# A change to a kernel

A Trainium2 kernel in raw Bass. Each change is traced through the code before it is run; then its result is given, and at the end why.

## The inputs

From the reference program:

~~~python
kernel_name = 'mk_flamingo_gated_d2_seqx_r4_65e72b'
~~~

The reference program's inputs, by name, type and shape:

~~~text
x: float32 [16, 256, 256]
ctx_1024: float32 [16, 256, 256]
g_xattn: float32 [2]
g_ffn: float32 [2]
L0_ffn_w_gate: float32 [704, 256]
L0_ffn_w_up: float32 [704, 256]
L0_ffn_w_down: float32 [256, 704]
L1_ffn_w_fc: float32 [1024, 256]
L1_ffn_b_fc: float32 [1024]
L1_ffn_w_proj: float32 [256, 1024]
L1_ffn_b_proj: float32 [256]
~~~

## The kernel

This version passes the check below. Parts that the changes do not touch are left out, as marked.

~~~python
from contextlib import ExitStack
import numpy as np
import concourse.bass as bass
from concourse import mybir
F32 = mybir.dt.float32
F32R = mybir.dt.float32r
BF16 = mybir.dt.bfloat16
I32 = mybir.dt.int32
U16 = mybir.dt.uint16
ALU = mybir.AluOpType
ACT = mybir.ActivationFunctionType
X = mybir.AxisListType.X
P = 128
B, T, D = 16, 256, 256
C = T // P
KD = D // P
I0 = 704
HALF = I0 // 2
I1 = 1024
# ... lines 20 to 22 left out
KH1 = I1 // P
NH = 16
HD = D // NH
# ... lines 26 to 37 left out
        self.j, self.par = j, par
        self.i = j * 2 + par
    def shifted(self, n):
        q, par = divmod(self.par + n, 2)
        other = Batch(self.j + q if q else self.j, par)
        if isinstance(other.i, int) and not 0 <= other.i < B:
            return None
        return other
    def count(self, each, k):
        return self.j * (2 * each) + (self.par * each + k)
def upto(steps, b, name):
    return b.count(len(steps), steps.index(name) + 1)
# ... lines 50 to 60 left out
def build(nc, x, ctx_1024, g_xattn, g_ffn, w_gate_up, w_down, w_fc, b_fc, w_proj, b_proj,
# ... lines 62 to 64 left out
    out_v = out.rearrange("(b c p) d -> b p c d", c=C, p=P)
    with ExitStack() as keep:
        def sb(name, shape, dt, scope=keep, side="left"):
            return scope.enter_context(nc.sbuf_tensor(name, shape, dt, side=side))
        xres = sb("xres", [P, B * C, D], F32)
        ctx = sb("ctx", [P, B * C, D], F32)
        gates = sb("gates", [P, 4], F32)
# ... lines 72 to 74 left out
        w_proj_t = sb("w_proj_t", [P, KH1, D], BF16)
        bias3 = sb("bias3", [P, I1 + D], BF16)
        ones3 = sb("ones3", [P, P], BF16)
# ... lines 78 to 80 left out
        def tiles(t, b):
            return t[:, bass.ds(b.i * C, C), :]
# ... lines 83 to 103 left out
V_HID1 = ["amax", "pow2", "magic"]
# ... lines 105 to 117 left out
def build_main(nc, load, loaded, out_v, g_xattn, g_ffn, w_gate_up, w_down, w_fc, b_fc, w_proj, b_proj, ident, decay,
               rope_cos, rope_sin, alibi, xres, ctx, gates, idf, idb, neg_half, f_eps,
               w1h, w1l, w2t, dec, w_fc_t, w_proj_t, bias3, ones3, tiles, free_layer0_weights):
    with ExitStack() as keep:
# ... lines 122 to 128 left out
        def sem(name):
            return keep.enter_context(nc.semaphore(name))
# ... lines 131 to 206 left out
        w3_raw = low("w3_raw", [P, I1 // P * D], F32)
        rope_set.close()
        left.close()
        F_NB, F_NBH = C * D // QB1, C * I1 // QB1
        w4_raw = low("w4_raw", [P, C * I1], F32)
        w3_codes = low("w3_codes", [P, I1 // P * D], BF16)
        w4_codes = low("w4_codes", [P, C * I1], BF16)
        left.close()
        f_hup = low("f_hup", [P, C * I1], F32)
        f_ht = low("f_ht", [P, 2, C, KH1, P], BF16)
        f_h = low("f_h", [P, 2, C * I1], F32)
        f_hcode = low("f_hcode", [P, 2, C, I1], BF16)
# ... lines 219 to 227 left out
        f_y = high("f_y", [P, 2, C, D], F32)
        f_hmag = high("f_hmag", [P, 2, F_NBH], F32)
# ... lines 230 to 249 left out
        f_ps_fc = [psum(f"f_ps_fc{c}", [P, 2, 512]) for c in range(C)]
# ... lines 251 to 271 left out
        f_hmax = f_small[:, 128:128 + F_NBH]
        v_xln, v_mix, v_yln, v_out = sem("v_xln"), sem("v_mix"), sem("v_yln"), sem("x2_ready")
        g_const, g_ln_step, g_ln = sem("g_ln_constants"), sem("g_ln_step"), sem("g_ln")
        v_yscale, v_yround, v_low = sem("v_yscale"), sem("v_yround"), sem("v_yt_low")
        v_mul, v_hscale, v_hround = sem("v_mul"), sem("v_hscale"), sem("v_hround")
        g_xsum, g_ys, g_yq, g_hs, g_hq = (sem(f"g_{n}") for n in ("xsum", "ys", "yq", "hs", "hq"))
        a_sq, a_xn, a_yn, a_yt = sem("a_sq"), sem("a_xnorm"), sem("a_ynorm"), sem("a_yt_high")
        a_ymag, a_hmag = sem("a_ymag"), sem("a_hmag")
        a_ht_first = sem("a_first_hidden_part")
        a_silu, a_ht = sem("a_silu"), sem("a_ht")
        t_r, t_yt, t_gu, t_ht, t_o = sem("t_r"), sem("t_yt"), sem("t_gu"), sem("t_ht"), sem("t_o")
        alone = sem("waits_alone")
        gates_loaded, const_loaded, bias_loaded = sem("gates_loaded"), sem("const_loaded"), sem("bias_loaded")
        gates_ready, idb_ready, g_laid = sem("gates_ready"), sem("idb_ready"), sem("g_constants_laid")
        bias_part, bias_rest, bias_placed = sem("bias_part"), sem("bias_rest"), sem("bias_placed")
        w_loaded = [sem(f"{name}_loaded") for name, _ in W_PARTS]
        v_w = [sem(f"{name}_steps") for name, _ in W_PARTS]
        a_wmag = [sem(f"{name}_magnitude") for name, _ in W_PARTS]
        t_w1, a_w1, v_w1low, t_w2, a_w2 = (sem(n) for n in ("t_w1", "w1_high_ready", "w1_low_ready", "t_w2", "w2_ready"))
        w34_loaded = [sem(f"w{n}_loaded") for n in (3, 4)]
        v_w34, g_w34_up, g_w34, t_w34, a_w34 = (sem(n) for n in ("v_w34", "w34_up", "w34_codes_ready", "t_w34", "w3_ready"))
        v_w4 = sem("w4_ready")
        w1_turns = [(kc, n0) for kc in range(KD) for n0 in (0, 4)] + [(kc, 8) for kc in range(KD)]
        def w1_span(k):
            kc, n0 = w1_turns[k]
            return kc, slice(n0 * P, min(n0 + 4, 2 * I0 // P) * P)
# ... lines 298 to 304 left out
        last = Batch(B // 2 - 1, 1)
        a_tables, a_bias_split = sem("tables_loaded"), sem("bias_split")
        a_laid = [sem("even_stack_laid_out"), sem("odd_stack_laid_out")]
        a_v_aug_laid = sem("v_aug_laid_out")
        a_v_qk, a_g_qk, a_v_max, a_v_out = sem("v_qk"), sem("g_qk"), sem("v_max"), sem("a_v_out")
        a_t_t, a_t_m, a_t_s, a_t_pv, a_t_out, a_t_mt = (sem(f"a_{n}") for n in ("t_t", "t_m", "t_s", "t_pv", "t_out", "t_mt"))
        a_v, a_t, a_exp, a_pv, a_mt = (sem(f"a_{n}") for n in ("a_v", "a_t", "a_exp", "a_pv", "a_mt"))
        a_max_row = [sem("even_max_rows"), sem("odd_max_rows")]
        a_alone = sem("a_waits_alone")
        f_v_ln, f_g_rstd, f_v_shift, f_a_norm = sem("f_v_ln"), sem("f_rstd_ready"), sem("f_shift_ready"), sem("f_normed")
        f_v_in, f_g_up, f_v_code = sem("f_v_in"), sem("f_xup_ready"), sem("f_xcode_ready")
# ... lines 316 to 321 stand in the diff
        f_a_stats, f_g_var = sem("f_a_stats"), sem("f_g_var")
        def f_blocks(t):
            return t.rearrange("p (q e) -> p q e", e=QB1)
        def f_spread(t, n):
            return t.unsqueeze(2).to_broadcast([P, n, QB1])
        last = Batch(B // 2 - 1, 1)
        lead = [Batch(n // 2, n % 2) for n in range(FFN_AHEAD)]
        def v_qk_steps(b):
            return V_QK if b.shifted(-1) else V_QK_FIRST
# ... lines 331 to 336 left out
        def _(sp):
            w1_v = w_gate_up.rearrange("(n p) d -> p n d", p=P)
            sp.dma_start(w_raw[WA][:, :].rearrange("p (n d) -> p n d", d=D), w1_v[:, 0:8, :]).then_inc(w_loaded[WA], 16)
            load(sp, first)
            sp.dma_start(w_raw[WB][:, :].rearrange("p (n d) -> p n d", d=D), w1_v[:, 8:, :]).then_inc(w_loaded[WB], 16)
            load(sp, second)
            sp.dma_start(w_raw[W2][:, :].rearrange("p (n d) -> p n d", d=I0),
                         w_down.rearrange("(n p) d -> p n d", p=P)).then_inc(w_loaded[W2], 16)
            sp.dma_start(a_cos[:, :], rope_cos).then_inc(a_tables, 16)
            sp.dma_start(a_sin[:, :], rope_sin).then_inc(a_tables, 16)
            sp.dma_start(a_bias[:, :], alibi).then_inc(a_tables, 16)
            def l0_load_next(b):
                if b.shifted(-2):
                    sp.wait_ge(loaded[b.par], b.j * 32)
                    load(sp, b)
            def at_place_max(b):
                sp.wait_ge(a_mt, b.count(1, 1))
                for half in range(2):
                    row = half * SLOT + R_MAX
                    sp.dma_start(a_stack_t[b.par][row:row + 1, 0, :, :].bitcast(F32),
                                 a_neg_max_t[half:NH:2, b.par, :].bitcast(F32)).then_inc(a_max_row[b.par], 16)
                if not b.shifted(-1):
                    sp.dma_start(w3_raw[:, :].rearrange("p (n d) -> p n d", d=D),
                                 w_fc.rearrange("(n p) d -> p n d", p=P)).then_inc(w34_loaded[0], 16)
                if b.shifted(1) and not b.shifted(2):
                    sp.dma_start(w4_raw[:, :].rearrange("p (n d) -> p n d", d=I1),
                                 w_proj.rearrange("(n p) d -> p n d", p=P)).then_inc(w34_loaded[1], 16)
            def ff_store(b):
# ... lines 365 to 370 stand in the diff
            over_batches(sp, l0_load_next)
            sp.wait_ge(bias_part, 3)
            sp.wait_ge(g_laid, 4)
            for part in range(3):
# ... lines 375 to 382 stand in the diff
                kc, n0 = w1_turns[k]
                part = WA if n0 < 8 else WB
                pe.wait_ge(v_w[part], len(V_W))
                if k >= 4:
                    pe.wait_ge(v_w1low, k - 3)
                for m, n in enumerate(range(n0, min(n0 + 4, 2 * I0 // P))):
                    at = (n - (0 if n0 < 8 else 8)) * D + kc * P
                    ins = nc.tensor.transpose(ps_gu[:, k % 4, m * P:(m + 1) * P], w_raw[part][:, at:at + P], idf[:, :])
                ins.then_inc(t_w1, 1)
            def turn_w2(k):
# ... lines 393 to 396 left out
                bank = (ps_ta, ps_tb)[k % 2]
                for m in range(4):
# ... lines 399 to 401 left out
                    ins = nc.tensor.transpose(bank[0:rows, m * P:(m + 1) * P], w_raw[W2][:, at:at + rows], idf[:, :])
                ins.then_inc(t_w2, 1)
            def turn_w34(k):
# ... lines 405 to 408 left out
                bank = a_ps_m[:, at].rearrange("p a t -> p (a t)").bitcast(BF16)
                for m in range(8):
                    if n == 0:
                        ins = nc.tensor.transpose(bank[:, m * P:(m + 1) * P],
                                                  w3_codes[:, m * D + at * P:m * D + (at + 1) * P], idb[:, :])
                    else:
                        col = (m % 2) * I1 + (4 * at + m // 2) * P
                        ins = nc.tensor.transpose(bank[:, m * P:(m + 1) * P], w4_codes[:, col:col + P], idb[:, :])
                ins.then_inc(t_w34, 1)
# ... lines 418 to 427 left out
            def l0_turn_input(b):
# ... lines 429 to 431 left out
                elif not b.shifted(-2):
                    pe.wait_ge(v_low, b.shifted(-1).count(1, 1))
                elif b.shifted(1):
                    pe.wait_ge(v_mix, b.shifted(1).count(1, 1))
                bank = flat(ps_r[:, :, :])
                for kc in range(KD):
                    for c in range(C):
                        ins = nc.tensor.transpose(bank[:, (kc * C + c) * P:(kc * C + c + 1) * P],
                                                  yq[:, c, kc * P:(kc + 1) * P], idf[:, :])
                ins.then_inc(t_yt, 1)
            def l0_gate_up(b):
# ... lines 443 to 446 left out
                for u in range(4):
                    c, half, slot = u // 2, u % 2, u % 2
# ... lines 449 to 453 left out
                    elif b.shifted(-1):
                        pe.wait_ge(v_mul, b.shifted(-1).count(4, u + 3))
                    for which in range(2):
                        at = which * I0 + half * HALF
                        cols = slice(at, at + HALF)
                        into = ps_gu[:, 2 * slot + which, 0:HALF]
                        for kc in range(KD):
                            nc.tensor.matmul(into, yth[:, kc, c, :], w1h[:, kc, cols], start=kc == 0, stop=False)
                            nc.tensor.matmul(into, yth[:, kc, c, :], w1l[:, kc, cols], start=False, stop=False)
                            ins = nc.tensor.matmul(into, ytl[:, kc, c, :], w1h[:, kc, cols], start=False, stop=kc == KD - 1)
                    ins.then_inc(t_gu, 1)
            def l0_turn_hidden(b, g):
# ... lines 466 to 472 left out
                elif b.shifted(-1):
                    pe.wait_ge(a_ht, b.shifted(-1).count(4, g + 3))
                bank = (ps_ta, ps_tb)[g % 2]
                for n in range(KH0 // 2):
                    k = first_k + n
                    rows = P if k < KH0 - 1 else LAST0
                    ins = nc.tensor.transpose(bank[0:rows, n * P:(n + 1) * P],
                                              hq[:, c * I0 + k * P:c * I0 + k * P + rows], idf[:, :])
                ins.then_inc(t_ht, 1)
            def l0_down(b, g):
# ... lines 483 to 489 left out
                for n in range(KH0 // 2):
# ... lines 491 to 494 left out
                    ins = nc.tensor.matmul(ps_o[:, c, :], hqt[0:rows, g, n, :], w2t[0:rows, k, :],
                                           start=k == 0, stop=k == KH0 - 1)
                ins.then_inc(t_o, 1)
# ... lines 498 to 518 left out
            def at_turn(b, g):
                if g == 0:
                    pe.wait_ge(a_g_qk, upto(g_qk_steps(b), b, "q_lo"))
                if g >= 2:
                    pe.wait_ge(a_t, b.count(TG, g - 1))
                elif b.shifted(-1) and g == 0:
                    pe.wait_ge(a_v_max, b.shifted(-1).count(MU, M_LAST_IN_T + 1))
                elif b.shifted(-2):
                    pe.wait_ge(a_exp, b.shifted(-2).count(SU, U_LAST_IN_T + 1))
                which = g % 2
                for n in range(2):
                    pair = 2 * (g // 2) + n
                    for c in range(C):
                        ins = nc.tensor.transpose(
                            a_ps_t[:, g % 2, (n * C + c) * P:(n * C + c + 1) * P],
                            a_stack[:, b.par, which, c, 2 * pair:2 * pair + 2, :].rearrange("p h s -> p (h s)"), idf[:, :])
                ins.then_inc(a_t_t, 1)
            def at_scores_for_max(b, m):
                quad, c, half = m // 4, m // 2 % 2, m % 2
                rows = slice(half * SLOT, (half + 1) * SLOT)
# ... lines 539 to 541 left out
                elif m == 1:
                    pe.wait_ge(a_t, b.count(TG, TG - 1))
                elif m == 2 and b.shifted(-1):
                    pe.wait_ge(a_mt, b.shifted(-1).count(1, 1))
                elif b.shifted(-1):
                    pe.wait_ge(a_v_max, b.shifted(-1).count(MU, MU))
                for n in range(2):
                    pair = 2 * quad + n
                    ins = nc.tensor.matmul(max_bank(m)[:, n, :], a_stack_t[b.par][rows, 0, pair, c * P:(c + 1) * P],
                                           a_stack_t[b.par][rows, 1, pair, :], start=True, stop=True)
                ins.then_inc(a_t_m, 1)
            def at_turn_max(b):
                pe.wait_ge(a_v_max, b.count(MU, MU))
                for c in range(C):
                    ins = nc.tensor.transpose(a_ps_m[0:NH, 0, 0, c * P:(c + 1) * P], a_maxima[:, b.par, c, :], idf[:, :])
                ins.then_inc(a_t_mt, 1)
            def at_scores(b, u):
                quad, kc, half = u // 4, u // 2 % 2, u % 2
                rows = slice(half * SLOT, (half + 1) * SLOT)
# ... lines 561 to 564 left out
                elif u >= 2:
                    pe.wait_ge(a_exp, b.count(SU, last_in_score_bank(b, u) + 1))
                elif u < 2 and b.shifted(-1):
                    pe.wait_ge(a_exp, b.shifted(-1).count(SU, SU + u - 1))
                for n in range(2):
                    pair = 2 * quad + n
                    ins = nc.tensor.matmul(score_bank(b, u)[:, n, :], a_stack_t[b.par][rows, 1, pair, kc * P:(kc + 1) * P],
                                           a_stack_t[b.par][rows, 0, pair, :], start=True, stop=True)
                ins.then_inc(a_t_s, 1)
            def at_times_v(b, g):
# ... lines 575 to 578 left out
                if kc == 0:
                    if quad >= 2:
                        pe.wait_ge(a_pv, b.count(4, quad - 1))
                    elif b.shifted(-1):
                        pe.wait_ge(a_v_out, upto(V_OUT, b.shifted(-1), f"share{quad}"))
                for n in range(4):
                    ins = nc.tensor.matmul(a_ps_pv[32 * n:32 * n + 32, quad % 2, 0:T], a_v_aug[:, b.par, kc, 4 * quad + n, :],
                                           a_probs[:, (2 * g + n % 2) % 8, n // 2, :], start=kc == 0, stop=kc == 1)
                ins.then_inc(a_t_pv, 1)
            def at_turn_out(b):
                pe.wait_ge(a_pv, b.count(4, 4))
                for c in range(C):
                    for quad in range(4):
                        ins = nc.tensor.transpose(a_ps_pv[:, c, quad * P:(quad + 1) * P], a_pv_t[:, quad, c * P:(c + 1) * P],
                                                  idf[:, :])
                    ins.then_inc(a_t_out, 1)
            def at_body(b):
                nxt = b.shifted(1)
                if not nxt:
                    at_turn_max(b)
                    pe.wait_ge(a_mt, B)
# ... lines 600 to 627 left out
                if not nxt:
                    pe.wait_ge(v_w4, 2)
                    pe.wait_ge(bias_placed, 48)
                    ff_fc(lead[0], 0)
                    ff_fc(lead[0], 1)
                at_times_v(b, PG - 1)
            def ff_turn_input(b):
# ... lines 635 to 637 left out
                if b.shifted(-3):
                    pe.wait_ge(f_a_h, b.shifted(-3).count(C, 1))
                bank = f_ps_x.bitcast(BF16)
                for kc in range(KD):
                    for c in range(C):
                        ins = nc.tensor.transpose(bank[:, (kc * C + c) * P:(kc * C + c + 1) * P],
                                                  f_xcode[:, b.par, c, kc * P:(kc + 1) * P], idb[:, :])
                ins.then_inc(f_t_x, 1)
            def ff_fc(b, u):
                c, half = u // 2, u % 2
                cols = slice(half * 512, (half + 1) * 512)
                if u == 0:
                    pe.wait_ge(f_a_x, b.count(1, 1))
                if b.shifted(-1):
                    pe.wait_ge(f_a_gelu, b.shifted(-1).count(4, u + 1))
                elif u >= 2:
                    pe.wait_ge(a_exp, SU * B)
                nc.tensor.matmul(f_ps_fc[u // 2][:, u % 2, :], ones3[:, :], bias3[:, cols], start=True, stop=False)
                for kc in range(KD):
                    ins = nc.tensor.matmul(f_ps_fc[u // 2][:, u % 2, :], f_xt[:, b.par, kc, c, :], w_fc_t[:, kc, cols],
                                           start=False, stop=kc == KD - 1)
                ins.then_inc(f_t_fc, 1)
            def ff_turn_hidden(b, c):
                pe.wait_ge(f_v_hcode, b.count(C, c + 1))
                if c == 0 and b.shifted(2):
                    pe.wait_ge(f_a_x, b.shifted(2).count(1, 1))
                if c == 1 and not b.shifted(-1):
                    pe.wait_ge(a_v_out, len(V_OUT) * B)
                if b.shifted(-1):
                    pe.wait_ge(f_a_h, b.shifted(-1).count(C, c + 1))
                for k in range(KH1):
# ... lines 669 to 674 stand in the diff
                if c == 0 and not b.shifted(-1):
                    pe.wait_ge(a_v_out, len(V_OUT) * B)
                nc.tensor.matmul(f_ps_o[:, c, :], ones3[:, :], bias3[:, I1:I1 + D], start=True, stop=False)
                pe.wait_ge(f_a_h, b.count(C, c + 1))
                for k in range(KH1):
                    ins = nc.tensor.matmul(f_ps_o[:, c, :], f_ht[:, b.par, c, k, :], w_proj_t[:, k, :],
                                           start=False, stop=k == KH1 - 1)
                ins.then_inc(f_t_o, 1)
            def ff_body(b):
                prv, fwd = b.shifted(-1), b.shifted(2)
# ... lines 685 to 697 stand in the diff
                    ff_turn_input(b.shifted(3))
                ff_turn_hidden(b, 1)
            pe.wait_ge(const_loaded, 32)
            l0_decayed_sum(first)
            l0_decayed_sum(second)
            for k in range(4):
                turn_w1(k)
            l0_decayed_sum(third)
            l0_turn_input(first)
# ... lines 707 to 709 left out
            pe.wait_ge(v_mul, last.count(4, 4))
            for g in range(TG):
                at_turn(first, g)
            l0_turn_hidden(last, 0)
            l0_turn_hidden(last, 1)
            at_scores_for_max(first, 0)
            at_scores_for_max(first, 1)
            l0_down(last, 0)
            l0_turn_hidden(last, 2)
            at_scores_for_max(first, 2)
            at_scores_for_max(first, 3)
            l0_down(last, 1)
            l0_turn_hidden(last, 3)
            at_scores_for_max(first, 4)
            l0_down(last, 2)
            at_scores_for_max(first, 5)
            l0_down(last, 3)
            for m in range(6, MU):
                at_scores_for_max(first, m)
            pe.wait_ge(v_out, B)
            over_batches(pe, at_body)
            ff_fc(lead[0], 2)
            ff_fc(lead[0], 3)
            ff_turn_input(lead[1])
            for u in range(4):
                ff_fc(lead[1], u)
# ... lines 736 to 743 stand in the diff
                act.wait_ge(v_w[part], upto_w("times"))
                nc.scalar.activation(w_mag[part][:, :], w_raw[part][:, :], ACT.Abs, scale=FP4_LIFT).then_inc(a_wmag[part], 1)
            def w1_high(k):
                kc, cols = w1_span(k)
                act.wait_ge(t_w1, k + 1)
                nc.scalar.copy(w1h[:, kc, cols], ps_gu[:, k % 4, 0:cols.stop - cols.start]).then_inc(a_w1, 1)
            def w2_out(k):
                act.wait_ge(t_w2, k + 1)
                bank = (ps_ta, ps_tb)[k % 2]
                for m in range(2):
                    rows = P if 2 * k + m < KH0 - 1 else LAST0
                    ins = nc.scalar.copy(w2t[0:rows, 2 * k + m, :], bank[0:rows, m * D:(m + 1) * D])
                ins.then_inc(a_w2, 1)
# ... lines 757 to 765 left out
            def l0_square(b):
# ... lines 767 to 769 left out
                nc.scalar.activation(sq[:, b.par], tiles(ctx, b), ACT.Square).then_inc(a_sq, 1)
            def l0_x_norm(b):
# ... lines 772 to 774 left out
                for c in range(C):
                    nc.scalar.activation(xn[:, b.par, c, :], tiles(xres, b)[:, c, :], ACT.Identity,
                                         bias=shift[:, b.par, 0, c:c + 1], scale=rstd[:, b.par, 0, c:c + 1]).then_inc(a_xn, 1)
            def l0_y_norm(b):
                act.wait_ge(g_ln, b.count(1, 3))
                act.sem_inc(alone, 1)
                for c in range(C):
                    nc.scalar.activation(yn[:, b.par, c, :], tiles(xres, b)[:, c, :], ACT.Identity,
# ... lines 783 to 793 left out
            def l0_hidden_out(b, g):
# ... lines 795 to 797 left out
                bank = (ps_ta, ps_tb)[g % 2]
                if g == 0:
                    nc.scalar.copy(hqt[:, 0, 0], bank[:, 0:P]).then_inc(a_ht_first, 1)
                    nc.scalar.copy(hqt[:, 0, 1:3].rearrange("p a b -> p (a b)"), bank[:, P:3 * P]).then_inc(a_ht, 1)
                elif g % 2 == 0:
                    nc.scalar.copy(hqt[:, g].rearrange("p a b -> p (a b)"), bank[:, 0:3 * P]).then_inc(a_ht, 1)
                else:
                    nc.scalar.copy(hqt[0:LAST0, g, 2, :], bank[0:LAST0, 2 * P:3 * P])
                    nc.scalar.copy(hqt[:, g, 0:2].rearrange("p a b -> p (a b)"), bank[:, 0:2 * P]).then_inc(a_ht, 1)
            def l0_y_magic(b):
                act.wait_ge(g_ys, b.count(1, 1))
                if b.shifted(-1):
                    act.wait_ge(v_yround, upto(V_ROUND, b.shifted(-1), "codes"))
                nc.scalar.activation(ymag[:, :], ys[:, :], ACT.Abs, scale=FP4_LIFT).then_inc(a_ymag, 1)
            def l0_hidden_magic(b):
                act.wait_ge(g_hs, b.count(1, 1))
                if b.shifted(-1):
                    act.wait_ge(v_hround, upto(V_ROUND, b.shifted(-1), "codes"))
# ... lines 816 to 854 left out
            def at_v_of(b):
                if b.shifted(-2):
                    act.wait_ge(a_t_pv, b.shifted(-2).count(PG, PG))
                elif b.i == 0:
                    act.wait_ge(a_v_aug_laid, 1)
                nc.scalar.copy(a_v_aug[:, b.par, :, :, 0:HD].rearrange("p c h d -> p (c h) d"),
                               tiles(ctx, b).rearrange("p c (h d) -> p (c h) d", d=HD)).then_inc(a_v, 1)
# ... lines 862 to 868 left out
            def at_exponent(b, u):
# ... lines 870 to 872 left out
                elif b.shifted(-1):
# ... lines 874 to 949 left out
            def ff_body(b):
                fwd = b.shifted(2)
# ... lines 952 to 997 left out
            for g in range(4):
                l0_hidden_out(last, g)
# ... lines 1000 to 1010 left out
        def _(pool):
# ... lines 1012 to 1015 left out
            def w34_round(n):
                raw, codes = ((w3_raw, w3_codes), (w4_raw, w4_codes))[n]
                magic_b = f_spread(bfp[:, n, :], C * I1 // QB1)
                pool.wait_ge(v_w34, 3 * n + 3)
                nc.gpsimd.tensor_tensor(f_blocks(raw[:, :]), f_blocks(raw[:, :]), magic_b, ALU.add).then_inc(g_w34_up, 1)
                pool.wait_ge(g_w34_up, n + 1)
                nc.gpsimd.tensor_tensor(f_blocks(codes[:, :]), f_blocks(raw[:, :]), magic_b, ALU.subtract).then_inc(g_w34, 1)
            def l0_ln_step(x_b, y_b):
                ln = slice(0 if x_b else 1, 2 if y_b else 1)
                at = x_b or y_b
                step = x_b.count(1, 0) if x_b else y_b.count(1, 2)
                if x_b:
                    pool.wait_ge(v_xln, upto(V_LN, x_b, "aggr1"))
                    if x_b.shifted(-2):
                        pool.wait_ge(a_xn, x_b.shifted(-2).count(C, C))
                if y_b:
                    pool.wait_ge(v_yln, upto(V_LN, y_b, "aggr1"))
# ... lines 1033 to 1035 left out
                nc.gpsimd.tensor_tensor(var[:, ln], mv[:, p, ln, :, 1], eps[:, ln], ALU.add).then_inc(g_ln_step, 1)
# ... lines 1037 to 1039 left out
                nc.gpsimd.tensor_tensor(neg_rstd[:, ln], rstd[:, p, ln], minus_one[:, ln], ALU.mult).then_inc(g_ln_step, 1)
                pool.wait_ge(g_ln_step, 3 * step + 3)
                nc.gpsimd.tensor_tensor(shift[:, p, ln], mv[:, p, ln, :, 0], neg_rstd[:, ln], ALU.mult).then_inc(g_ln, 1)
            def l0_x_sum(b):
                pool.wait_ge(v_mix, b.count(1, 1))
                nc.gpsimd.tensor_tensor(tiles(xres, b), tiles(xres, b), mix[:, b.par], ALU.add).then_inc(g_xsum, 1)
            def l0_y_scaled(b):
                pool.wait_ge(v_yscale, upto(V_SCALE, b, "rinv"))
                if b.shifted(-1):
                    pool.wait_ge(v_yround, upto(V_ROUND, b.shifted(-1), "up"))
                nc.gpsimd.tensor_tensor(blocks(ys[:, :]), blocks(flat(yn[:, b.par])), spread(yrinv[:, b.par], NBY),
                                        ALU.mult).then_inc(g_ys, 1)
            def l0_y_quantised(b):
                pool.wait_ge(v_yround, upto(V_ROUND, b, "codes"))
                if b.shifted(-1):
                    pool.wait_ge(t_yt, b.shifted(-1).count(1, 1))
                nc.gpsimd.tensor_tensor(blocks(flat(yq[:, :, :])), blocks(ycode[:, :]), spread(yscale[:, b.par], NBY),
                                        ALU.mult).then_inc(g_yq, 1)
            def l0_hidden_scaled(b):
                pool.wait_ge(v_hscale, upto(V_SCALE, b, "rinv"))
                if b.shifted(-1):
                    pool.wait_ge(v_hround, upto(V_ROUND, b.shifted(-1), "up"))
                nc.gpsimd.tensor_tensor(blocks(hs[:, :]), blocks(h[:, :]), spread(hrinv[:, b.par], NBH), ALU.mult).then_inc(g_hs, 1)
            def l0_hidden_quantised(b):
                pool.wait_ge(v_hround, upto(V_ROUND, b, "codes"))
                if b.shifted(-1):
                    pool.wait_ge(t_ht, b.shifted(-1).count(4, 4))
                nc.gpsimd.tensor_tensor(blocks(hq[:, :]), blocks(hcode[:, :]), spread(hscale[:, b.par], NBH),
                                        ALU.mult).then_inc(g_hq, 1)
# ... lines 1069 to 1091 left out
            def at_low_part(b, which):
                pool.wait_ge(a_v_qk, upto(v_qk_steps(b), b, ("q_hi", "k_hi")[which]))
# ... lines 1094 to 1097 left out
            def at_k_parts(b):
                kb = tiles(ctx, b).rearrange("p c d -> p (c d)")
                if not b.shifted(-1):
                    pool.wait_ge(a_tables, 48)
                nc.gpsimd.tensor_tensor(a_part_cos[:, 1, :], kb, a_cos[:, :], ALU.mult).then_inc(a_g_qk, 1)
                nc.gpsimd.tensor_tensor(a_part_sin[:, 1, :], kb, a_sin[:, :], ALU.mult).then_inc(a_g_qk, 1)
            def at_rstd(b):
                pool.wait_ge(a_v_qk, upto(v_qk_steps(b), b, "var"))
                nc.gpsimd.tensor_tensor(a_rstd[:, b.par], a_var[:, b.par], neg_half[:, :], ALU.pow).then_inc(a_g_qk, 1)
            def at_q_parts(b):
                qb = a_qn[:, :, :].rearrange("p c d -> p (c d)")
                pool.wait_ge(a_v_qk, upto(v_qk_steps(b), b, "norm1"))
                nc.gpsimd.tensor_tensor(a_part_cos[:, 0, :], qb, a_cos[:, :], ALU.mult).then_inc(a_g_qk, 1)
                nc.gpsimd.tensor_tensor(a_part_sin[:, 0, :], qb, a_sin[:, :], ALU.mult).then_inc(a_g_qk, 1)
            def at_body(b):
# ... lines 1113 to 1119 left out
                elif b.shifted(1):
                    w34_round(0)
                    w34_round(1)
            def ff_input_rstd(b):
                var = f_var[:, b.par]
                if b.shifted(-ON_VECTOR):
                    pool.wait_ge(f_a_stats, b.shifted(-ON_VECTOR).count(2 * C, 2 * C))
                    nc.gpsimd.tensor_tensor(f_var_eps[:, b.par], var, f_eps[:, :], ALU.add).then_inc(f_g_var, 1)
                    pool.wait_ge(f_g_var, b.shifted(-ON_VECTOR).count(1, 1))
                    var = f_var_eps[:, b.par]
                else:
                    pool.wait_ge(f_v_ln, upto(V_LN1, b, "var"))
# ... lines 1132 to 1134 left out
            def ff_input_up(b):
                pool.wait_ge(f_v_in, upto(V_IN1, b, "magic"))
                if b.shifted(-1):
                    pool.wait_ge(f_v_code, b.shifted(-1).count(1, 1))
                nc.gpsimd.tensor_tensor(f_blocks(f_xup[:, :]), f_blocks(f_xn[:, b.par]), f_spread(f_xmag[:, b.par], F_NB),
                                        ALU.add).then_inc(f_g_up, 1)
            def ff_hidden_up(b):
                pool.wait_ge(f_v_hid, upto(V_HID1, b, "magic"))
                if b.shifted(-1):
                    pool.wait_ge(f_v_hcode, b.shifted(-1).count(C, C))
                nc.gpsimd.tensor_tensor(f_blocks(f_hup[:, :]), f_blocks(f_h[:, b.par]), f_spread(f_hmag[:, b.par], F_NBH),
                                        ALU.add).then_inc(f_g_hup, 1)
# ... lines 1147 to 1153 stand in the diff
                    ff_input_rstd(lead[5])
                if b.shifted(6):
                    ff_input_rstd(b.shifted(6))
            nc.gpsimd.memset(f_eps[:, :], EPS)
            nc.gpsimd.memset(neg_half[:, :], -0.5).then_inc(g_laid, 1)
            nc.gpsimd.memset(eps[:, :, :], EPS).then_inc(g_const, 1)
            nc.gpsimd.memset(minus_one[:, :, :], -1.0).then_inc(g_const, 1)
            nc.gpsimd.memset(pow_half[:, :, :], -0.5).then_inc(g_const, 1)
            nc.gpsimd.memset(bias3[:, :], 0.0).then_inc(g_laid, 1)
            nc.gpsimd.memset(ones3[:, :], 0.0).then_inc(g_laid, 1)
            pool.wait_ge(g_laid, 3)
            nc.gpsimd.memset(ones3[0:3, :], 1.0).then_inc(g_laid, 1)
# ... lines 1166 to 1185 left out
            l0_hidden_quantised(last)
# ... lines 1187 to 1202 left out
        def _(dve):
            def l0_stats_of(b, ln, done):
                p = b.par
                for c in range(C):
                    nc.vector.bn_stats(stats[:, p, ln, c, :], tiles(xres, b)[:, c, :]).then_inc(done, 1)
# ... lines 1208 to 1210 left out
                for c in range(C):
                    dve.wait_ge(done, upto(V_LN, b, f"stats{c}"))
# ... lines 1213 to 1218 left out
            def l0_x_mix(b):
# ... lines 1220 to 1223 left out
                nc.vector.scalar_tensor_tensor(flat(mix[:, b.par]), flat(ps_r[:, :, :]), gates[:, 0:1], flat(xn[:, b.par]),
                                               ALU.mult, ALU.mult).then_inc(v_mix, 1)
# ... lines 1226 to 1229 left out
            def l0_scales_of(b, amax, rinv, done):
                dve.wait_ge(done, upto(V_SCALE, b, "amax"))
                nc.vector.tensor_scalar(amax, amax, 1.0 / 6.0, 1e-12, ALU.mult, ALU.max).then_inc(done, 1)
                dve.wait_ge(done, upto(V_SCALE, b, "scale"))
# ... lines 1234 to 1241 left out
            def l0_y_round(b):
                dve.wait_ge(a_ymag, b.count(1, 1))
                nc.vector.scalar_tensor_tensor(yup[:, :], ymag[:, :], FP4_FLOOR, ys[:, :], ALU.max, ALU.add).then_inc(v_yround, 1)
                dve.wait_ge(v_yround, upto(V_ROUND, b, "up"))
# ... lines 1246 to 1253 left out
            def l0_multiply(b, u):
                c, half = u // 2, u % 2
# ... lines 1256 to 1258 left out
                at = c * I0 + half * HALF
                nc.vector.tensor_tensor(h[:, at:at + HALF], sg[:, u, :], ps_gu[:, 2 * (u % 2) + 1, 0:HALF],
                                        ALU.mult).then_inc(v_mul, 1)
# ... lines 1262 to 1268 left out
            def l0_hidden_up(b):
                dve.wait_ge(a_hmag, b.count(1, 1))
                nc.vector.scalar_tensor_tensor(hup[:, :], hmag[:, :], FP4_FLOOR, hs[:, :], ALU.max, ALU.add).then_inc(v_hround, 1)
            def l0_hidden_codes(b):
                dve.wait_ge(v_hround, upto(V_ROUND, b, "up"))
# ... lines 1274 to 1276 left out
            def l0_add_ffn(b):
                dve.wait_ge(t_o, b.count(4, 4))
                nc.vector.scalar_tensor_tensor(tiles(xres, b), ps_o[:, :, :], gates[:, 2:3], tiles(xres, b),
                                               ALU.mult, ALU.add).then_inc(v_out, 1)
# ... lines 1281 to 1368 left out
            def w34_magic(n):
# ... lines 1370 to 1376 left out
                nc.vector.tensor_scalar(to, to, TINY, BFP_MAGIC, ALU.max, ALU.mult).then_inc(v_w34, 1)
            def w4_out(at):
                dve.wait_ge(t_w34, at + 3)
                nc.vector.tensor_copy(w_proj_t[:, 4 * at:4 * at + 4, :].rearrange("p k n -> p (k n)"),
# ... lines 1381 to 1394 left out
            def at_qk_a(b):
                p = b.par
                for c in range(C):
                    nc.vector.bn_stats(a_stats[:, p, c, :], tiles(xres, b)[:, c, :]).then_inc(a_v_qk, 1)
                for c in range(C):
                    dve.wait_ge(a_v_qk, upto(v_qk_steps(b), b, f"stats{c}"))
                    dve.sem_inc(a_alone, 1)
                    nc.vector.bn_aggr(a_mv[:, p, c, :], a_stats[:, p, c, :]).then_inc(a_v_qk, 1)
                dve.wait_ge(a_v_qk, upto(v_qk_steps(b), b, "aggr1"))
                nc.vector.tensor_scalar(a_var[:, p], a_mv[:, p, :, 1], EPS, None, ALU.add).then_inc(a_v_qk, 1)
            def at_qk_norm(b):
                p = b.par
                dve.wait_ge(a_g_qk, upto(g_qk_steps(b), b, "rstd"))
                nc.vector.tensor_scalar(a_rstd4[:, p], a_rstd[:, p], HD ** -0.5, None, ALU.mult).then_inc(a_v_qk, 1)
                dve.wait_ge(a_v_qk, upto(v_qk_steps(b), b, "rstd4"))
                for c in range(C):
                    nc.vector.tensor_scalar(a_qn[:, c, :], tiles(xres, b)[:, c, :], a_mv[:, p, c, 0:1],
                                            a_rstd4[:, p, c:c + 1], ALU.subtract, ALU.mult).then_inc(a_v_qk, 1)
            def at_halves(t, which):
                return t[:, which, :].rearrange("p (h a d) -> p h a d", a=2, d=HD // 2)
            def at_rope(b, which):
                dve.wait_ge(a_g_qk, upto(g_qk_steps(b), b, ("q_sin", "k_sin")[which]))
                nc.vector.tensor_tensor(at_halves(a_roped, which), at_halves(a_part_cos, which), at_halves(a_part_sin, which)[:, :, ::-1, :],
                                        ALU.add).then_inc(a_v_qk, 1)
            def at_high_part(b, which):
                step = (R_HI2, HD)[which]
                dve.wait_ge(a_v_qk, upto(v_qk_steps(b), b, ("rope_q", "rope_k")[which]))
# ... lines 1422 to 1430 left out
            def at_row_max(b, m):
                quad, c, half = m // 4, m // 2 % 2, m % 2
# ... lines 1433 to 1435 left out
                nc.vector.tensor_reduce(a_maxima[:, b.par, c, 4 * quad + half:4 * quad + half + 3:2], max_bank(m), X,
                                        ALU.max).then_inc(a_v_max, 1)
            def at_add_attention(b):
                for c in range(C):
                    bank = a_ps_pv[:, c, :].rearrange("p (h s) -> p h s", s=2 * HD)
                    dve.wait_ge(a_t_out, b.count(2, c + 1))
                    nc.vector.reciprocal(a_denom[:, c, :], bank[:, :, HD]).then_inc(a_v_out, 1)
                for c in range(C):
                    bank = a_ps_pv[:, c, :].rearrange("p (h s) -> p h s", s=2 * HD)
                    dve.wait_ge(a_v_out, upto(V_OUT, b, f"recip{c}"))
                    nc.vector.tensor_tensor(a_attn[:, c, :].rearrange("p (h d) -> p h d", d=HD), bank[:, :, 0:HD],
                                            a_denom[:, c, :].unsqueeze(2).to_broadcast([P, NH, HD]), ALU.mult).then_inc(a_v_out, 1)
                dve.wait_ge(a_v_out, upto(V_OUT, b, "share1"))
                nc.vector.scalar_tensor_tensor(tiles(xres, b).rearrange("p c d -> p (c d)"), a_attn[:, :, :].rearrange("p c d -> p (c d)"),
                                               gates[:, 1:2], tiles(xres, b).rearrange("p c d -> p (c d)"),
                                               ALU.mult, ALU.add).then_inc(a_v_out, 1)
# ... lines 1452 to 1471 left out
            def ff_input_stats(b):
                p = b.par
                for c in range(C):
                    nc.vector.bn_stats(f_stats[:, p, c, :], tiles(xres, b)[:, c, :]).then_inc(f_v_ln, 1)
# ... lines 1476 to 1478 left out
                for c in range(C):
                    dve.wait_ge(f_v_ln, upto(V_LN1, b, f"stats{c}"))
                    dve.sem_inc(f_alone, 1)
                    nc.vector.bn_aggr(f_mv[:, p, c, :], f_stats[:, p, c, :]).then_inc(f_v_ln, 1)
                dve.wait_ge(f_v_ln, upto(V_LN1, b, "aggr1"))
                nc.vector.tensor_scalar(f_var[:, p], f_mv[:, p, :, 1], EPS, None, ALU.add).then_inc(f_v_ln, 1)
            def ff_input_shift(b):
# ... lines 1486 to 1489 left out
                nc.vector.scalar_tensor_tensor(f_shift[:, b.par], mean, unit, f_rstd[:, b.par],
                                               ALU.mult, ALU.mult).then_inc(f_v_shift, 1)
            def ff_norm(b):
                dve.wait_ge(f_v_shift, b.count(1, 1))
                dve.wait_ge(f_g_up, b.shifted(-2).count(1, 1))
                for c in range(C):
                    nc.vector.tensor_scalar(f_xn[:, b.par, c * D:(c + 1) * D], tiles(xres, b)[:, c, :], f_rstd[:, b.par, c:c + 1],
                                            f_shift[:, b.par, c:c + 1], ALU.mult, ALU.add).then_inc(f_a_norm, 1)
            def ff_input_magic(b):
                if b.shifted(-1):
                    dve.wait_ge(f_v_in, upto(V_IN1, b.shifted(-1), "magic"))
                dve.wait_ge(f_a_norm, b.count(C, C))
                nc.vector.tensor_reduce(f_xmax, f_blocks(f_xn[:, b.par]), X, ALU.max, apply_absolute_value=True).then_inc(f_v_in, 1)
                dve.wait_ge(f_v_in, upto(V_IN1, b, "amax"))
# ... lines 1504 to 1507 left out
                dve.wait_ge(f_v_in, upto(V_IN1, b, "pow2"))
                nc.vector.tensor_scalar(f_xmag[:, b.par], f_xmax, TINY, BFP_MAGIC, ALU.max, ALU.mult).then_inc(f_v_in, 1)
            def ff_input_codes(b):
# ... lines 1511 to 1513 left out
                nc.vector.tensor_tensor(f_xcode[:, b.par].rearrange("p c (q e) -> p (c q) e", e=QB1),
                                        f_blocks(f_xup[:, :]), f_spread(f_xmag[:, b.par], F_NB), ALU.subtract).then_inc(f_v_code, 1)
            def ff_hidden_magic(b):
                p = b.par
                if b.shifted(-1):
                    dve.wait_ge(f_v_hid, upto(V_HID1, b.shifted(-1), "magic"))
                dve.wait_ge(f_a_gelu, b.count(4, 4))
                nc.vector.tensor_reduce(f_hmax, f_blocks(f_h[:, p]), X, ALU.max, apply_absolute_value=True).then_inc(f_v_hid, 1)
                dve.wait_ge(f_v_hid, upto(V_HID1, b, "amax"))
                nc.vector.tensor_scalar(f_hmax.bitcast(I32), f_hmax.bitcast(I32), 0x7F800000, None,
                                        ALU.bitwise_and).then_inc(f_v_hid, 1)
                if b.shifted(-2):
# ... lines 1526 to 1533 stand in the diff
                half = slice(c * I1, (c + 1) * I1)
                mags = slice(c * F_NBH // C, (c + 1) * F_NBH // C)
                nc.vector.tensor_tensor(f_blocks(f_hcode[:, b.par, c]), f_blocks(f_hup[:, half]),
                                        f_spread(f_hmag[:, b.par, mags], F_NBH // C), ALU.subtract).then_inc(f_v_hcode, 1)
            def ff_add_ffn(b):
                dve.wait_ge(f_t_o, b.count(C, C))
# ... lines 1540 to 1545 stand in the diff
                    ff_add_ffn(b.shifted(-2))
                if b.shifted(1):
                    ff_hidden_magic(b.shifted(1))
                if b.shifted(5):
                    ff_input_shift(b.shifted(5))
# ... lines 1551 to 1556 stand in the diff
            dve.wait_ge(const_loaded, 32)
            nc.vector.tensor_copy(idb[:, :], idf[:, :]).then_inc(idb_ready, 1)
            w_scale(WA)
            l0_x_stats(first)
            w_times(WA)
            l0_x_stats(second)
            w_scale(WB)
            dve.wait_ge(gates_ready, 1)
            l0_x_mix(first)
# ... lines 1566 to 1587 left out
            dve.wait_ge(t_gu, last.count(4, 4))
# ... lines 1589 to 1593 left out
            l0_hidden_up(last)
            l0_hidden_codes(last)
            l0_add_ffn(last.shifted(-1))
# ... lines 1597 to 1601 left out
            for m in range(MU):
                at_row_max(first, m)
                if m == 5:
                    l0_add_ffn(last)
# ... lines 1606 to 1609 left out
            dve.wait_ge(a_g_qk, len(G_QK) * B)
            dve.wait_ge(a_t, TG * B)
# ... lines 1612 to 1627 left out
            ff_input_shift(lead[3])
            ff_norm(lead[3])
            ff_input_stats(lead[4])
            ff_input_codes(lead[2])
            ff_input_magic(lead[3])
            ff_input_shift(lead[4])
            ff_hidden_magic(lead[0])
            at_last_pv_out(last)
            ff_input_stats(lead[5])
# ... lines 1637 to 1643 stand in the diff
    lag = t[None, :] - t[:, None]
    near = np.where(lag >= 0, DECAY ** np.maximum(lag, 0).astype(np.float64), 0.0)
    far = DECAY ** (lag + P).astype(np.float64)
    decay = np.stack([near, far], axis=1).astype(f32)
    inv_freq = (1.0 / f32(10000.0) ** (np.arange(0, HD, 2, dtype=f32) / f32(HD))).astype(f32)
    freqs = np.outer(np.arange(T, dtype=f32), inv_freq)
    cos, sin = np.cos(freqs), np.sin(freqs)
    per_head = [np.concatenate([cos, cos], 1), np.concatenate([sin, -sin], 1)]
    cos_t, sin_t = (np.tile(a, (1, NH)).reshape(C, P, D).transpose(1, 0, 2).reshape(P, C * D).astype(f32) for a in per_head)
# ... lines 1653 to 1658 left out
def kernel(x, ctx_1024, g_xattn, g_ffn, L0_ffn_w_gate, L0_ffn_w_up, L0_ffn_w_down,
# ... lines 1660 to 1662 left out
    arrays = {
        "x": np.asarray(x).reshape(B * T, D), "ctx_1024": np.asarray(ctx_1024).reshape(B * T, D),
# ... lines 1665 to 1672 left out
    out = nc.dram_tensor("out_x", (B * T, D), F32, kind="ExternalOutput").ap()
    build(nc, *args, out)
    r = run_bass_kernel_spmd(nc, [arrays], core_ids=[0])
    return r.results[0]["out_x"].reshape(B, T, D)
~~~

## The check

Each version is built for the chip and then run in the instruction-level simulator with its race detector on. The run must end, and the outputs must be finite and agree with the reference within bounds. A version can fail by a data race, a semaphore race, a deadlock, NaN or inf, wrong values, a read of memory that it has not written, or a refusal by the build. The simulator fills memory that was never written with NaN and refuses most reads of bytes that still belong to an earlier tile. The race detector takes semaphore waits and drains, with what follows from them, as order. Queue order serves between TensorE's matmuls and transposes, except in the row-tile case below; on another engine it does not order a compute instruction's write after an earlier compute instruction's read, whatever the distance. It also counts as data races, when nothing orders them, two engines on one PSUM bank and 32-partition quadrant, reads included; two matmuls from different row tiles of one tiling mode into one bank and quadrant; and two Pool instructions in which different Q7 cores both read or both write the same 16 partitions, the cores being counted from each operand's start partition. A wait on an engine's compute instruction covers its earlier compute instructions. Most reads of SBUF or PSUM bytes last written under another tensor's name are refused, padding included.

## Change 1, to the kernel above

~~~diff
--- before.py
+++ after.py
@@ -316,6 +316,7 @@
         f_v_hid, f_g_hup, f_v_hcode, f_v_y = sem("f_v_hid"), sem("f_hup_ready"), sem("f_hcode_ready"), sem("f_v_y")
         f_t_x, f_t_fc, f_t_h, f_t_o = sem("f_t_x"), sem("f_t_fc"), sem("f_t_h"), sem("f_t_o")
         f_a_x, f_a_gelu, f_a_h = sem("f_a_x"), sem("f_a_gelu"), sem("f_a_h")
+        f_last_stored, f_v_last_up = sem("last_halves_stored"), sem("last_hup_ready")
         f_stored = [sem("even_rows_stored"), sem("odd_rows_stored")]
         f_stores_begun = sem("stores_begun")
         f_alone = sem("f_waits_alone")
@@ -365,6 +366,11 @@
                 if b.shifted(-2):
                     sp.wait_ge(f_stored[b.par], b.j * 16)
                     sp.sem_inc(f_stores_begun, 1)
+                if not b.shifted(1):
+                    for c in range(C):
+                        sp.wait_ge(f_v_y, b.count(1, 1 + c))
+                        sp.dma_start(out_v[b.i][:, c], f_y[:, b.par, c]).then_inc(f_last_stored, 16)
+                    return
                 sp.wait_ge(f_v_y, b.count(1, 1))
                 sp.sem_inc(f_stores_begun, 1)
                 sp.dma_start(out_v[b.i], f_y[:, b.par]).then_inc(f_stored[b.par], 16)
@@ -375,8 +381,9 @@
                 sp.dma_start(bias3[part:part + 1, :].rearrange("o (q n) -> o q n", n=P), bparts[:, part, :]).then_inc(bias_placed, 16)
             over_batches(sp, at_place_max)
             over_batches(sp, ff_store)
-            for s in f_stored:
-                sp.wait_ge(s, 16 * (B // 2))
+            sp.wait_ge(f_last_stored, C * 16)
+            sp.wait_ge(f_stored[0], 16 * (B // 2))
+            sp.wait_ge(f_stored[1], 16 * (B // 2 - 1))
         @block.tensor
         def _(pe):
             def turn_w1(k):
@@ -669,6 +676,14 @@
                     ins = nc.tensor.transpose(f_ps_h[c][:, :].bitcast(BF16)[:, k * P:(k + 1) * P],
                                               f_hcode[:, b.par, c, k * P:(k + 1) * P], idb[:, :])
                 ins.then_inc(f_t_h, 1)
+            def ff_last_proj(b, c):
+                bank = f_ps_fc[c][:, 0, 0:D]
+                pe.wait_ge(f_a_gelu, b.count(4, 4))
+                nc.tensor.matmul(bank, ones3[:, :], bias3[:, I1:I1 + D], start=True, stop=False)
+                pe.wait_ge(f_a_h, b.count(C, c + 1))
+                for k in range(KH1):
+                    ins = nc.tensor.matmul(bank, f_ht[:, b.par, c, k, :], w_proj_t[:, k, :], start=False, stop=k == KH1 - 1)
+                ins.then_inc(f_t_o, 1)
             def ff_proj(b, c):
                 if c == 0 and b.shifted(-1):
                     pe.wait_ge(f_v_y, b.shifted(-1).count(1, 1))
@@ -685,13 +700,16 @@
                 if fwd:
                     ff_fc(fwd, 0)
                     ff_fc(fwd, 1)
+                if fwd and not fwd.shifted(1):
+                    ff_fc(fwd, 2)
+                    ff_fc(fwd, 3)
                 if prv:
                     ff_proj(prv, 0)
-                if fwd:
+                if fwd and fwd.shifted(1):
                     ff_fc(fwd, 2)
                 if prv:
                     ff_proj(prv, 1)
-                if fwd:
+                if fwd and fwd.shifted(1):
                     ff_fc(fwd, 3)
                 ff_turn_hidden(b, 0)
                 if b.shifted(3):
@@ -736,8 +754,8 @@
             at_turn_out(last)
             ff_turn_input(lead[2])
             over_batches(pe, ff_body, FFN_AHEAD, FFN_BEHIND)
-            ff_proj(last, 0)
-            ff_proj(last, 1)
+            ff_last_proj(last, 0)
+            ff_last_proj(last, 1)
         @block.scalar
         def _(act):
             def w_magnitude(part):
@@ -1147,7 +1165,8 @@
             def ff_body(b):
                 if not b.shifted(-1):
                     ff_input_up(b.shifted(3))
-                ff_hidden_up(b)
+                if b.shifted(1):
+                    ff_hidden_up(b)
                 if b.shifted(-1) and b.shifted(3):
                     ff_input_up(b.shifted(3))
                 if not b.shifted(-1):
@@ -1526,8 +1545,17 @@
                     dve.wait_ge(f_v_hcode, b.shifted(-2).count(C, C))
                 dve.wait_ge(f_v_hid, upto(V_HID1, b, "pow2"))
                 nc.vector.tensor_scalar(f_hmag[:, p], f_hmax, TINY, BFP_MAGIC, ALU.max, ALU.mult).then_inc(f_v_hid, 1)
+            def ff_last_up(b, c):
+                half = slice(c * I1, (c + 1) * I1)
+                mags = slice(c * F_NBH // C, (c + 1) * F_NBH // C)
+                dve.wait_ge(f_v_hid, upto(V_HID1, b, "magic"))
+                dve.wait_ge(f_v_hcode, b.shifted(-1).count(C, C))
+                nc.vector.tensor_tensor(f_blocks(f_hup[:, half]), f_blocks(f_h[:, b.par, half]),
+                                        f_spread(f_hmag[:, b.par, mags], F_NBH // C), ALU.add).then_inc(f_v_last_up, 1)
             def ff_hidden_codes(b, c):
-                if c == 0:
+                if not b.shifted(1):
+                    dve.wait_ge(f_v_last_up, c + 1)
+                elif c == 0:
                     dve.wait_ge(f_g_hup, b.count(1, 1))
                 if b.shifted(-2):
                     dve.wait_ge(f_t_h, b.shifted(-2).count(C, c + 1))
@@ -1540,6 +1568,11 @@
                 if b.shifted(-2):
                     dve.wait_ge(f_stored[b.par], b.j * 16)
                 nc.vector.scalar_tensor_tensor(f_y[:, b.par], f_ps_o[:, :, :], gates[:, 3:4], tiles(xres, b),
+                                               ALU.mult, ALU.add).then_inc(f_v_y, 1)
+            def ff_last_add(b, c):
+                dve.wait_ge(f_t_o, b.count(C, c + 1))
+                dve.wait_ge(f_stored[b.par], b.j * 16)
+                nc.vector.scalar_tensor_tensor(f_y[:, b.par, c], f_ps_fc[c][:, 0, 0:D], gates[:, 3:4], tiles(xres, b)[:, c, :],
                                                ALU.mult, ALU.add).then_inc(f_v_y, 1)
             def ff_body(b):
                 if b.shifted(-2):
@@ -1551,6 +1584,8 @@
                 if b.shifted(3):
                     ff_input_codes(b.shifted(3))
                 for c in range(C):
+                    if not b.shifted(1):
+                        ff_last_up(b, c)
                     ff_hidden_codes(b, c)
                 if b.shifted(4):
                     ff_input_magic(b.shifted(4))
@@ -1637,7 +1672,8 @@
             at_add_attention(last)
             over_batches(dve, ff_body, FFN_AHEAD, FFN_BEHIND)
             ff_add_ffn(last.shifted(-1))
-            ff_add_ffn(last)
+            for c in range(C):
+                ff_last_add(last, c)
 def constants():
     f32 = np.float32
     t = np.arange(P)
~~~

### Trace

1. The diff, hunk by hunk.
- Two new semaphores: `f_last_stored`, `f_v_last_up`.
- SP `ff_store`: batch 15 is stored in two halves, counted on `f_last_stored`. The tail waits become 32, 128 and 112.
- PE: new `ff_last_proj` writes `f_ps_fc[c][:, 0, 0:D]`. In `ff_body`, `ff_fc(fwd, 2)` and `ff_fc(fwd, 3)` move ahead of `ff_proj(prv, 0)` when fwd is the last batch. The tail calls `ff_last_proj`.
- Pool: no `ff_hidden_up` for batch 15.
- DVE: new `ff_last_up` writes `f_hup` halves, codes of batch 15 wait on `f_v_last_up`, and new `ff_last_add` reads `f_ps_fc[c]` and writes `f_y[:, 1, c]`.

2. Counts of `f_v_y`. `count(each, k)` gives j*2*each + par*each + k. Batch 15 is j=7, par=1, so `b.count(1, 1 + c)` gives 16 and 17. `ff_add_ffn` runs for batches 0..14 and leaves 15; `ff_last_add` brings 16 and 17. Batch 14's store waits for 15. Each value has one producer, in DVE order. `ff_proj(14, 0)` waits for batch 13's 14, which is unchanged.

3. Counts of the stores. Even batches give 8 × 16 = 128. Odd batches 1..13 give 7 × 16 = 112, and 15 no longer adds. The tail waits match. `ff_last_add` waits `f_stored[1] >= b.j * 16` = 112, which means that store 13 has landed; so overwriting `f_y[:, 1]` is safe. The two halves share `f_last_stored`, but the only wait is the full 32, which the Trainium skill (DMA: Bandwidth & Descriptors) supports: only the full increment says that all data landed. Is `out_v[15][:, c]` shaped [P, D] like `f_y[:, 1, c]`? Yes.

4. Does a waiter miss the dropped second `sem_inc(f_stores_begun, 1)`? No printed line waits on it. Does the early `return` depend on a register batch? `not b.shifted(1)` holds only where `i` is an int equal to 15. `at_place_max` already tests `shifted(2)` under the same call of `over_batches`; the body of that helper is left out.

5. PSUM of `ff_last_proj`. `f_ps_fc[c]` is [P, 2, 512], two banks per c, so the target is half of bank 0 of each tensor. The last writers are `ff_fc(15, 0)` and `ff_fc(15, 2)`, and the readers are the gelus of batch 15. `pe.wait_ge(f_a_gelu, b.count(4, 4))` is 28*2 + 4 + 4 = 64, every gelu unit. So no ACT read is open on these banks. The first matmul has `start=True`, which clears the bits of the whole bank; no other group is open in it. The later ones accumulate on columns 0..255 only.

6. Can PE and DVE meet in one bank at the end? DVE reads `f_ps_fc[0][:, 0]` after `f_t_o >= count(2, 1)` = 28+2+1 = 31. PE then writes `f_ps_fc[1][:, 0]`, another bank. `ff_add_ffn(14)` reads `f_ps_o`, which PE no longer writes, so the missing `f_v_y` wait is not needed. `f_t_o`: 30 from batches 0..14, then 31 and 32. Consistent.

7. Operands of `ff_last_proj`: same ones3, bias3, f_ht and w_proj_t as `ff_proj`, with `f_a_h` = 31 and 32 before reading each `f_ht` half. `ff_last_add` takes one PSUM tensor, one SBUF tensor and a [P,1] gate; legal. All shapes are [P, 256].

8. PE reordering, b=13, fwd=15. New order: fc(15,0..3), proj(12,0), proj(12,1), turn_hidden(13,0). fc(15,2) and fc(15,3) wait for gelu(14) units 3 and 4. Could gelu(14) need proj(12), which now sits behind? Gelu(14) needs fc(14,*), issued in PE body 12, and the `f_h` parity 0 free, that is Pool's hup(12). That needs magic(12), in DVE body 11, and hcode(11), also DVE body 11. DVE `ff_add_ffn(12)` is in DVE body 14. None of these reaches proj(12). ACT's own body is left out; its hidden copy of batch 12 needs turns in PE body 12 and, for the `f_ht` slot, proj(10). Nothing printed makes a cycle.

9. Does an earlier fc lose a cover? A wait on fc(15,2) used to imply proj(12,0). `f_ht` parity 0 is next written for batch 14, after turn_hidden(14), which PE issues behind proj(12). That cover survives. For b=12 and below `fwd.shifted(1)` exists and the order is unchanged. For b=14, 15 fwd is None and both branches skip.

10. Removed Pool step. Who waits for `f_g_hup` of batch 15? The printed one is `ff_hidden_codes`, which now takes `f_v_last_up >= c + 1`. A waiter guarding `f_h` reuse would belong to batch 17, which does not exist. ACT lines are unseen.

11. `ff_last_up(15, c)`. It reads `f_hmag[:, 1]` after `upto(V_HID1, b, "magic")` = 48, and `f_h[:, 1]`, which `ff_hidden_magic(15)` already ordered by `f_a_gelu` 64 in DVE body 14. It writes `f_hup`, whose last readers are codes(14, 0..1): `f_v_hcode >= 30` covers both. The last writer, Pool hup(14), was waited for by `f_g_hup` in codes(14, 0). Same-engine read after write closes with `dve.wait_ge(f_v_last_up, c + 1)`, for c=0 at 1 and for c=1 at 2.

12. Values: fp32 add of magic rounds on VectorE as on Pool, written to the fp32 `f_hup`; subtracting magic then gives the same codes. `half` has 1024 elements and `mags` has F_NBH/2 blocks, consistent with `ff_hidden_codes`.

13. DVE body 15 order: add(13), then up and codes for c=0, then for c=1. codes(15) wait `f_t_h` of batch 13, issued in PE body 13. PE turn_hidden(15, c) waits `f_v_hcode` 31 and 32. Then ACT copies, then `ff_last_proj`. DVE add(14) needs proj(14) in PE body 15, which needs `f_a_h` of 14 and `f_v_y` 14, given by add(13). No circle.

14. Weighing: the riskiest new access is PE reusing the `f_ps_fc` banks under gelu reads, closed by `pe.wait_ge(f_a_gelu, b.count(4, 4))`. Next is `f_hup` rewritten by DVE, closed by the `f_v_hcode` wait. What stays open are the unseen ACT body and the `over_batches` helper. The forecast is that the version should pass.

Verdict before the run: it passes the check (chance of passing: 88 in 100).

### Result

The version passed the check.

## Why change 1 passed

A near version deadlocked:

~~~text
DeadlockException: Deadlock detected!
simulate(): machine quiescent with 5 timeline(s) still parked — deadlock:
  The program has branches, so an instruction said to be still to come may never run.
  Core 0: SP is stuck at I-8183 (UnconditionalBranch, just after kernel.py:372): odd_rows_stored (Sem210) is 112 and must be >= 128. Everything found on this core that adds to it has run; SP I-189 (DMACopy, kernel.py:376) is the last in program order.
  Core 0: PE is stuck at I-8191 (EventSemaphore, just after kernel.py:685): barrier_Pool_Activation_PE_DVE_SP_release (Sem97) is 0 and must be >= 1. PL I-8198 (EventSemaphore) would add 4, but comes 1 instruction after I-8197, where PL is stuck.
[cut]
~~~

From that version to this one:

~~~diff
--- before.py
+++ after.py
@@ -383,6 +383,6 @@
             over_batches(sp, ff_store)
             sp.wait_ge(f_last_stored, C * 16)
-            for s in f_stored:
-                sp.wait_ge(s, 16 * (B // 2))
+            sp.wait_ge(f_stored[0], 16 * (B // 2))
+            sp.wait_ge(f_stored[1], 16 * (B // 2 - 1))
         @block.tensor
         def _(pe):
~~~

The easiest place to break is SP's tail wait on the odd-row semaphore. `if not b.shifted(1):` sends batch 15 down a separate path: its two half stores add to `f_last_stored` and `return` skips the store that adds to `f_stored[b.par]`. Only odd batches 1 to 13 still add there: 7 × 16 = 112.

The tail now asks for that sum, `sp.wait_ge(f_stored[1], 16 * (B // 2 - 1))` = 112. Even batches still give 8 × 16 = 128. The halves of batch 15 are covered by `sp.wait_ge(f_last_stored, C * 16)` = 32, the total of both.

The near version looped over `f_stored` with `16 * (B // 2)` = 128 for both. Its message says that `odd_rows_stored` is 112, must be at least 128, and that everything found that adds to it has run. The rule, from the code and the message: a wait must not exceed the sum of the increments that are really issued. The parked PE was at a barrier, likely a consequence of SP never finishing.

The other large risk, PE reusing `f_ps_fc` banks, is closed by `pe.wait_ge(f_a_gelu, b.count(4, 4))`, value 64. How a chip would run either version: not run.

The trace in hindsight. Step 3 decided it: it recounted 128, 112 and 32 against the increments, exactly the place where the near version stopped. The counts recompute: `f_v_y` 16 and 17, `f_t_o` 31 and 32, `f_a_gelu` 64, `f_v_hid` 48, `f_v_hcode` 30. Steps 4, 8, 10 and 13 leaned on the left-out `over_batches` helper or ACT body. The pass settles, for the simulator, that these gave no deadlock or reported race in this version. Step 14 ranked the PSUM reuse as riskiest and `f_hup` next; the near run shows that the tail count was at least as easy to get wrong, though step 3 had closed it.

To carry over. When one iteration's completion is moved to another semaphore, recount every remaining wait on the old one, final drains included, against the increments still issued. Check each parity separately where a loop gave them the same total.
